# Pool queue between the first row gather and the expert loop: accumulator gather order and pacing of the list scatters

A Trainium2 kernel in raw Bass, reviewed for correctness before it was run.

## The reference

~~~python
import numpy as np
import jax
import jax.numpy as jnp
def _softmax(x, axis=-1):
    return jax.nn.softmax(x, axis=axis)
def _gelu(x):
    return jax.nn.gelu(x, approximate=True)
def _silu(x):
    return jax.nn.silu(x)
def _sigmoid(x):
    return jax.nn.sigmoid(x)
def _layernorm(x, axis=-1, eps=1e-05):
    m = jnp.mean(x, axis=axis, keepdims=True)
    v = jnp.var(x, axis=axis, keepdims=True)
    return (x - m) / jnp.sqrt(v + eps)
def _scatter_add(tgt, idx, src, axis=0):
    return tgt.at[idx].add(src)
def _segment_sum(src, seg, n):
    return jax.ops.segment_sum(src, seg, n)
kernel_name = 'mk_flamingo_gated_d1_seqx_r4_ab3ac4'
def setup_inputs(seed: int=0):
    np.random.seed(seed)
    _w = jnp.asarray
    def _rec_inputs():
        import jax
        import jax.numpy as jnp
        _rk = jax.random.key(seed)
        x = -7.109e-05 + 0.9999 * jax.random.normal(jax.random.fold_in(_rk, 1), (4, 512, 512), jnp.float32)
        _lenS = 512 - jax.random.randint(jax.random.fold_in(_rk, 7), (4,), 0, max(1, 512 // 4) + 1, jnp.int32)
        _lenS2 = 512 - jax.random.randint(jax.random.fold_in(_rk, 8), (4,), 0, max(1, 512 // 4) + 1, jnp.int32)
        _ctx_2048P = jax.random.normal(jax.random.fold_in(_rk, 11), (4, 16, 512), jnp.float32)
        _ctx_2048c = jax.random.dirichlet(jax.random.fold_in(_rk, 511), 0.3 * jnp.ones((16,), jnp.float32), (4, 512))
        _ctx_2048t = jnp.einsum('bsk,bkd->bsd', _ctx_2048c, _ctx_2048P)
        _ctx_2048t = _ctx_2048t * jax.lax.rsqrt(jnp.mean(jnp.square(_ctx_2048t)) + 1e-12) * 0.953939
        ctx_2048 = -3.05549e-07 + 0.0199987 * (_ctx_2048t + 0.3 * jax.random.normal(jax.random.fold_in(_rk, 611), (4, 512, 512), jnp.float32))
        _g = jax.random.normal(jax.random.fold_in(_rk, 9001), (2, 1), jnp.float32)
        _g = jnp.sign(_g) * jnp.maximum(jnp.abs(_g), 1.0) + (_g == 0) * 1.0
        g_xattn = _g[0]
        g_ffn = _g[1]
        return (x, ctx_2048, g_xattn, g_ffn)
    x, ctx_2048, g_xattn, g_ffn = _rec_inputs()
    def _L0_xattn_setup():
        import jax, jax.numpy as jnp
        import numpy as np
        FP8_MAX = 448.0
        ACT_EPS = 0.0001
        W_EPS = 1e-06
        BLK = 128
        def quant_dequant_act_1x128(x):
            E, M, K = x.shape
            xb = x.reshape(E, M, K // BLK, BLK)
            amax = jnp.max(jnp.abs(xb), axis=-1, keepdims=True)
            safe = jnp.maximum(amax, ACT_EPS)
            q = (xb * (FP8_MAX / safe)).astype(jnp.float8_e4m3fn)
            return (q.astype(jnp.float32) * (safe / FP8_MAX)).reshape(E, M, K)
        def quant_dequant_weight_128x128(w):
            E, N, K = w.shape
            wb = w.reshape(E, N // BLK, BLK, K // BLK, BLK)
            amax = jnp.max(jnp.abs(wb), axis=(2, 4), keepdims=True)
            safe = jnp.maximum(amax, W_EPS)
            q = (wb * (FP8_MAX / safe)).astype(jnp.float8_e4m3fn)
            return (q.astype(jnp.float32) * (safe / FP8_MAX)).reshape(E, N, K)
        key = jax.random.key(seed)
        kx, kw = jax.random.split(key)
        E, M, K, N = (8, 1024, 512, 512)
        x = jax.random.normal(kx, (E, M, K), dtype=jnp.float32)
        weight = jax.random.normal(kw, (E, N, K), dtype=jnp.float32) * 0.02
        return {'x': x, 'weight': weight}
    _L0_xattn_all = _L0_xattn_setup()
    _L0_xattn_in = {k: v for k, v in _L0_xattn_all.items() if k in ()}
    del _L0_xattn_all
    def _L0_ffn_setup():
        import jax, jax.numpy as jnp
        import numpy as np
        import math
        D_MODEL = 512
        D_FF = 2048
        NUM_EXPERTS = 8
        TOP_K = 2
        CAPACITY_FACTOR = 1.25
        BATCH, SEQ = (4, 512)
        def _moe_forward(x, Wg, w1, w2):
            B, T, d = x.shape
            S = B * T
            E, K = (NUM_EXPERTS, TOP_K)
            C = math.ceil(CAPACITY_FACTOR * S * K / E)
            xr = x.reshape(S, d)
            probs = jax.nn.softmax(xr @ Wg, axis=-1)
            gate_vals, expert_idx = jax.lax.top_k(probs, K)
            flat_e = expert_idx.reshape(-1)
            oh = jax.nn.one_hot(flat_e, E, dtype=jnp.int32)
            pos = jnp.sum((jnp.cumsum(oh, axis=0) - 1) * oh, axis=1)
            kept = pos < C
            i = jnp.arange(S * K)
            slot = i % K * S + i // K
            sentinel = S * K
            pos_w = jnp.where(kept, pos, C)
            dispatch_mask = jnp.full((E, C), sentinel, dtype=jnp.int32)
            dispatch_mask = dispatch_mask.at[flat_e, pos_w].set(slot.astype(jnp.int32), mode='drop')
            combine_weights = (gate_vals * kept.reshape(S, K)).T
            dispatched = xr[dispatch_mask.reshape(-1) % S].reshape(E, C, d)
            h = jax.nn.relu(jnp.einsum('ecd,edf->ecf', dispatched, w1))
            expert_out = jnp.einsum('ecf,efd->ecd', h, w2)
            rerouted = jnp.zeros((S * K + 1, d), dtype=expert_out.dtype)
            rerouted = rerouted.at[dispatch_mask.reshape(-1)].set(expert_out.reshape(-1, d))
            rerouted = rerouted[:-1].reshape(K, S, d)
            out = jnp.einsum('ks,ksm->sm', combine_weights, rerouted)
            return out.reshape(B, T, d)
        key = jax.random.key(seed)
        k1, k2, k3, k4 = jax.random.split(key, 4)
        x = jax.random.normal(k1, (BATCH, SEQ, D_MODEL), dtype=jnp.float32)
        Wg = jax.random.normal(k2, (D_MODEL, NUM_EXPERTS), dtype=jnp.float32) * 0.02
        w1 = jax.random.normal(k3, (NUM_EXPERTS, D_MODEL, D_FF), dtype=jnp.float32) * 0.02
        w2 = jax.random.normal(k4, (NUM_EXPERTS, D_FF, D_MODEL), dtype=jnp.float32) * 0.02
        return {'x': x, 'Wg': Wg, 'w1': w1, 'w2': w2}
    _L0_ffn_all = _L0_ffn_setup()
    _L0_ffn_in = {k: v for k, v in _L0_ffn_all.items() if k in ('Wg', 'w1', 'w2')}
    del _L0_ffn_all
    return {'x': x, 'ctx_2048': ctx_2048, 'g_xattn': g_xattn, 'g_ffn': g_ffn, 'L0_ffn_Wg': _L0_ffn_in['Wg'], 'L0_ffn_w1': _L0_ffn_in['w1'], 'L0_ffn_w2': _L0_ffn_in['w2']}
def reference(x, ctx_2048, g_xattn, g_ffn, L0_ffn_Wg, L0_ffn_w1, L0_ffn_w2):
    import jax
    import jax.numpy as jnp
    def _L0_xattn_ref(x, weight):
        import jax, jax.numpy as jnp
        import numpy as np
        FP8_MAX = 448.0
        ACT_EPS = 0.0001
        W_EPS = 1e-06
        BLK = 128
        def quant_dequant_act_1x128(x):
            E, M, K = x.shape
            xb = x.reshape(E, M, K // BLK, BLK)
            amax = jnp.max(jnp.abs(xb), axis=-1, keepdims=True)
            safe = jnp.maximum(amax, ACT_EPS)
            q = (xb * (FP8_MAX / safe)).astype(jnp.float8_e4m3fn)
            return (q.astype(jnp.float32) * (safe / FP8_MAX)).reshape(E, M, K)
        def quant_dequant_weight_128x128(w):
            E, N, K = w.shape
            wb = w.reshape(E, N // BLK, BLK, K // BLK, BLK)
            amax = jnp.max(jnp.abs(wb), axis=(2, 4), keepdims=True)
            safe = jnp.maximum(amax, W_EPS)
            q = (wb * (FP8_MAX / safe)).astype(jnp.float8_e4m3fn)
            return (q.astype(jnp.float32) * (safe / FP8_MAX)).reshape(E, N, K)
        xq = quant_dequant_act_1x128(x)
        wq = quant_dequant_weight_128x128(weight)
        return jnp.einsum('emk,enk->emn', xq, wq)
    def _L0_ffn_ref(x, Wg, w1, w2):
        import jax, jax.numpy as jnp
        import numpy as np
        import math
        D_MODEL = 512
        D_FF = 2048
        NUM_EXPERTS = 8
        TOP_K = 2
        CAPACITY_FACTOR = 1.25
        BATCH, SEQ = (4, 512)
        def _moe_forward(x, Wg, w1, w2):
            B, T, d = x.shape
            S = B * T
            E, K = (NUM_EXPERTS, TOP_K)
            C = math.ceil(CAPACITY_FACTOR * S * K / E)
            xr = x.reshape(S, d)
            probs = jax.nn.softmax(xr @ Wg, axis=-1)
            gate_vals, expert_idx = jax.lax.top_k(probs, K)
            flat_e = expert_idx.reshape(-1)
            oh = jax.nn.one_hot(flat_e, E, dtype=jnp.int32)
            pos = jnp.sum((jnp.cumsum(oh, axis=0) - 1) * oh, axis=1)
            kept = pos < C
            i = jnp.arange(S * K)
            slot = i % K * S + i // K
            sentinel = S * K
            pos_w = jnp.where(kept, pos, C)
            dispatch_mask = jnp.full((E, C), sentinel, dtype=jnp.int32)
            dispatch_mask = dispatch_mask.at[flat_e, pos_w].set(slot.astype(jnp.int32), mode='drop')
            combine_weights = (gate_vals * kept.reshape(S, K)).T
            dispatched = xr[dispatch_mask.reshape(-1) % S].reshape(E, C, d)
            h = jax.nn.relu(jnp.einsum('ecd,edf->ecf', dispatched, w1))
            expert_out = jnp.einsum('ecf,efd->ecd', h, w2)
            rerouted = jnp.zeros((S * K + 1, d), dtype=expert_out.dtype)
            rerouted = rerouted.at[dispatch_mask.reshape(-1)].set(expert_out.reshape(-1, d))
            rerouted = rerouted[:-1].reshape(K, S, d)
            out = jnp.einsum('ks,ksm->sm', combine_weights, rerouted)
            return out.reshape(B, T, d)
        return _moe_forward(x, Wg, w1, w2)
    x = x + jnp.tanh(g_xattn[0]) * _L0_xattn_ref(_layernorm(x, axis=-1), ctx_2048)
    x = x + jnp.tanh(g_ffn[0]) * _L0_ffn_ref(_layernorm(x, axis=-1), L0_ffn_Wg, L0_ffn_w1, L0_ffn_w2)
    return x
_drawn_inputs = setup_inputs
def setup_inputs(seed=0):
    import zlib
    import numpy as np
    out = dict(_drawn_inputs(seed))
    spreads = {}
    factors = {}
    for name, (base, spread) in spreads.items():
        noise = np.random.default_rng([zlib.crc32(name.encode()), seed]).standard_normal(out[name].shape)
        drawn = base * np.exp(spread * noise) if base else spread * noise
        out[name] = jnp.asarray(drawn.astype(out[name].dtype))
    for name, factor in factors.items():
        out[name] = (out[name] * factor).astype(out[name].dtype)
    return out
~~~

## The kernel before

This version passed the check below.

Parts that the change does not touch are left out, as marked.

~~~python
from contextlib import ExitStack
import concourse.bass as bass
from concourse import mybir
F32 = mybir.dt.float32
F16 = mybir.dt.float16
BF16 = mybir.dt.bfloat16
I32 = mybir.dt.int32
ALU = mybir.AluOpType
ACT = mybir.ActivationFunctionType
X = mybir.AxisListType.X
P = 128
B, T, D = 4, 512, 512
E, F = 8, 2048
S = B * T
C = 640
MT = T // P
NT = S // P
KD = D // P
NF = F // P
NS = C // P
WIDE = 512
FULL = WIDE // P
REST = C - WIDE
PART = 32
PARTS = REST // PART
ORDER = [0, 1, FULL, 2, 3]
EPS = 1e-5
FP8_MAX = 448.0
ACT_EPS, W_EPS = 1e-4, 1e-6
EXPONENT = 0x7F800000
SNAP = 2.0 ** 20 * (1.0 + 2.0 ** -6)
SNAP_MIN = 1.5 * 2.0 ** 14 * (1.0 + 2.0 ** -6)
JC = KD * MT
GROUPS = ((0, 8), (8, 12), (12, 16))
NORMS = ((0, 4), (4, 8), (8, 12), (12, 15), (15, 16))
FIRST_KEPT = 6
W_TOP = 32.0
NORM_TOP = 1024.0
W_LEAST = 2.0 ** -100
GATE_SCALE = 2.0 ** 14
SKIP = 4096.0
def need(eng, sem, value):
    if not isinstance(value, int) or value > 0:
        eng.wait_ge(sem, value)
def alone(eng, sem):
    eng.sem_inc(sem, 1)
class Chain:
    def __init__(self, eng, sem, base, steps):
        self.eng, self.sem, self.base, self.steps, self.n = eng, sem, base, steps, 0
    def step(self, ins):
        ins.then_inc(self.sem, 1)
        self.n += 1
        self.eng.wait_ge(self.sem, self.base + self.n)
    def end(self):
        assert self.n == self.steps, (self.n, self.steps)
def build(nc, x, ctx_in, g_xattn, g_ffn, wg, w1, w2, out, xsplit, lists):
    with ExitStack() as stack:
        def sb(name, shape, dt):
            return stack.enter_context(nc.sbuf_tensor(name, shape, dt))
        def ps(name, shape, dt):
            return stack.enter_context(nc.psum_tensor(name, shape, dt))
        def sem(name):
            return stack.enter_context(nc.semaphore(name))
        x_t = x.rearrange("b (m p) d -> p (b m) d", p=P)
        ctx_t = ctx_in.rearrange("b (k p) n -> b p k n", p=P)
        out_t = out.rearrange("b (m p) d -> b p m d", p=P)
        out_rows = out.rearrange("b t d -> (b t) d")
        xsplit_t = xsplit.rearrange("(b m p) c -> b p m c", p=P, m=MT)
        w1_t = w1.rearrange("e (k p) f -> e p k f", p=P)
        w2_t = w2.rearrange("e (f p) d -> e p f d", p=P)
        lists_t = lists.rearrange("(e s p) c -> e p s c", p=P, s=NS)
        lists_flat = lists.rearrange("(p r) c -> p (r c)", p=P)
        wg_t = wg.rearrange("(k p) e -> p k e", p=P)
        w1_stage = sb("w1_stage", [P, KD, F], F32)
        w2_stage = sb("w2_stage", [P, NF, D], F32)
        w1_split = sb("w1_split", [P, 2, KD, F], F16)
        KB = 256
        region = sb("region", [P, 102 * KB], F32)
        def cut(start_kib, kib, dt=F32):
            piece = region[:, start_kib * KB:(start_kib + kib) * KB]
            return piece if dt == F32 else piece.bitcast(dt)
        w2_split = cut(0, 32, F16).rearrange("p (h f d) -> p h f d", h=2, f=NF)
        hidden = cut(32, 32, F16).rearrange("p (h f c) -> p h f c", h=2, f=NF)
        hidden_rest = cut(64, 8, F16).rearrange("p (h f r c) -> p h f r c", h=2, r=PARTS, f=NF)
        rest_rows = cut(64, 8, F16).rearrange("p (h n) -> p h n", h=2)[:, :, 0:NF * PART]
        xT = cut(72, 10, F16).rearrange("p (j c) -> p j c", j=2 * KD)
        x_slots = cut(82, 10, F16).rearrange("p (s c) -> p s c", s=NS)
        acc = cut(92, 10).rearrange("p (s d) -> p s d", s=NS)
        x_all = cut(0, 32).rearrange("p (i d) -> p i d", i=NT)
        xq = [cut(40, 8), cut(32, 8)]
        ctx_late = [cut(48, 8), cut(56, 8)]
        xqT_odd = cut(64, 8)
        xn = cut(72, 8).rearrange("p (m d) -> p m d", m=MT)
        xn_split = cut(80, 8, F16).rearrange("p (m h d) -> p m h d", m=MT, h=2)
        xnT = cut(88, 8).rearrange("p (m k t) -> p m k t", m=MT, k=KD)
        logits, prob, chosen, pos = (
            cut(96, 2)[:, j * NT * E:(j + 1) * NT * E].rearrange("p (i e) -> p i e", i=NT) for j in range(4))
        small = cut(98, 4)
        ident32 = small[:, 0:P]
        ones32 = small[:, P:2 * P]
        c_most_diag = small[0:JC, 2 * P:2 * P + JC]
        c_most = small[0:JC, 2 * P + JC:2 * P + JC + 1]
        c_deq, c_up, x_deq, x_up = (
            small[:, 3 * P + j * B * JC:3 * P + (j + 1) * B * JC].rearrange("p (b j) -> p b j", b=B) for j in range(4))
        c_all, x_top, x_safe = (small[:, 5 * P + j * JC:5 * P + (j + 1) * JC] for j in range(3))
        c_top = small[:, 6 * P:6 * P + JC]
        warm = small[:, 7 * P:7 * P + 2]
        rooms = w1_split[:, :, :, :].rearrange("p h k f -> p (h k f)").bitcast(F32)
        def room(start_kib, kib, dt=F32):
            piece = rooms[:, start_kib * KB:(start_kib + kib) * KB]
            return piece if dt == F32 else piece.bitcast(dt)
        xqT = [room(0, 8), xqT_odd]
        x_mag = room(8, 4, BF16)
        unread = room(28, 4, BF16)
        c_mag = [room(12, 4, BF16), room(16, 4, BF16)]
        w2_rooms = w2_stage[:, :, :].rearrange("p f d -> p (f d)")
        ctx = [w2_rooms[:, 0:8 * KB], w2_rooms[:, 8 * KB:16 * KB]] + ctx_late
        ident16 = sb("ident16", [P, P], F16)
        before = sb("before", [P, P], F16)
        ones16 = sb("ones16", [P, P], F16)
        lower_e = sb("lower_e", [P, E, E], F32)
        slot_iota = sb("slot_iota", [P, C], F16)
        wg_sb = sb("wg_sb", [P, KD, E], F32)
        gains = sb("gains", [P, 2], F32)
        tanhs = sb("tanhs", [P, 2], F32)
        bn = sb("bn", [P, MT, 6], F32)
        mv = sb("mv", [P, MT, 2], F32)
        neg_mean = sb("neg_mean", [P, 2, MT], F32)
        var_eps = sb("var_eps", [P, 2, MT], F32)
        std = sb("std", [P, 2, MT], F32)
        std2 = sb("std2", [P, MT], F32)
        rstd = sb("rstd", [P, MT], F32)
        bn2 = sb("bn2", [P, 2, MT, 6], F32)
        mv2 = sb("mv2", [P, NT, 2], F32)
        shift = sb("shift", [P, NT], F32)
        var_eps2 = sb("var_eps2", [P, NT], F32)
        std_b = sb("std_b", [P, NT], F32)
        std2_b = sb("std2_b", [P, NT], F32)
        rstd_b = sb("rstd_b", [P, NT], F32)
        squares = sb("squares", [P, 2, KD], F32)
        norms = sb("norms", [P, 2], F32)
        chosen16 = sb("chosen16", [P, NT, E], F16)
        loads = sb("loads", [P, E], I32)
        row_a = sb("row_a", [P, NT], F32)
        codes = sb("codes", [P, NT, E], F32)
        first_code = sb("first_code", [P, E], F32)
        marks = sb("marks", [P, NT, 3], F16)
        notes = sb("notes", [P, 2, NT, 2], F32)
        goals = sb("goals", [P, 2, NT], I32)
        code_of = sb("code_of", [P, 2, NT], F32)
        unused = sb("unused", [P, 2, NT], F32)
        zeros = sb("zeros", [P, 2 * E * C // P], F32)
        here_gates = sb("here_gates", [P, 2, NT, E], F32)
        entries = sb("entries", [P, NS, 2], F32)
        slot_now = sb("slot_now", [P, NT], F32)
        found = sb("found", [P, NS, 3], F32)
        empty = sb("empty", [P, NS], F32)
# ... lines 158 to 177 left out
        def products(f):
            return mm1[0][:, f % 2, :]
        rest1 = mm1[1][:, 0, :].rearrange("p (f c) -> p f c", f=NF)
        rest1_flat = mm1[1][:, 0, :]
# ... lines 182 to 189 left out
        def rest_piece(h, c):
            if c == 0:
                return rest_rows[:, h, :].rearrange("p (f c) -> p f c", f=NF)
            return hidden_rest[:, h, :, c, :]
        def group_of(i):
            return [i0 <= i < i1 for i0, i1 in GROUPS].index(True)
        def norm_of(i):
            return [i0 <= i < i1 for i0, i1 in NORMS].index(True)
        def logits_of(g):
            return late_logit_ps if g == 2 else logit_ps
        def xqT_of(b):
            return xqT[b % 2].rearrange("p (m k t) -> p m k t", m=MT, k=KD)
        xT_banks = [xT_ps, mm2[0][:, :].bitcast(F16).rearrange("p (j t) -> p j t", j=2 * KD)]
        spare_ps = xT_ps[:, :, :].rearrange("p j t -> p (j t)").bitcast(F32)
# ... lines 204 to 209 left out
        def first_onehot(i):
            if i < FIRST_KEPT:
                return cut(32, 8, F16)[:, i * C:(i + 1) * C]
            return cut(48, 16, F16)[:, (i - FIRST_KEPT) * C:(i - FIRST_KEPT + 1) * C]
        found_ps = marks_ps[:, 0:NS * 3].rearrange("p (s c) -> p s c", s=NS)
        names = """consts_in w1_in0 w1_in1 w1_in2 w1_in3 w2_in0 w2_in1
        w2_in2 w2_in3 rows_out split_out const_base consts tanh_ready prep
        var1 std1_ready centred x_up_ready x_mag_ready x_rounded xT_turned xqT_ready
        ctop ctop_turned ctop_diag ctop_all c_kept c_up_ready c_mag_ready c_rounded
# ... lines 219 to 221 left out
        peak1_in peak1_out peak2_in peak2_out scale1_ready scale2_ready scaling
        peaked now_ready w1_hi w1_lo w2_hi w2_lo mm1_done hidden_hi hidden_done mm2_done combined
        turned_slots sp_passed rest_first rest_turned rest_kept rest_more rest_hi rest_lo rest2_done rest2_read rest_sum""".split()
        q = {n: sem(n) for n in names}
# ... lines 226 to 238 left out
        FIND_STEPS, SCALE_STEPS = 2, 3
        WF = NF // KD
        block = stack.enter_context(nc.Block())
        @block.sync
        def _(sp):
# ... lines 244 to 262 left out
            def store_rows(b):
                sp.wait_ge(q["rows_new"], (b + 1) * MT)
                sp.dma_start(out_t[b], x_all[:, b * MT:(b + 1) * MT, :]).then_inc(q["rows_out"], 16)
            load_w1(0, None)
            sp.wait_ge(q["prod_done"], 2 * MT)
            load_w2(0, None)
            for b in range(B):
                store_split(b, 0)
                store_split(b, 1)
                store_rows(b)
            def turn_slots(n):
                sp.wait_ge(q["mm1_done"], n * NF)
                alone(sp, q["sp_passed"])
                for s in range(NS):
                    if s == FULL:
                        sp.wait_ge(q["rest_first"], n)
                        alone(sp, q["sp_passed"])
                        sp.wait_ge(q["rest_more"], n * (PARTS - 1))
                        alone(sp, q["sp_passed"])
                    sp.wait_ge(x_got[s], 16 * n + 16)
                    alone(sp, q["sp_passed"])
                    sp.dma_start_transpose(xT[:, :, s * P:(s + 1) * P], x_slots[:, s, :]).then_inc(xT_in[s], 16)
            sp.wait_ge(x_got[FULL], 16)
            sp.dma_start_transpose(xT[:, :, FULL * P:NS * P], x_slots[:, FULL, :]).then_inc(xT_in[FULL], 16)
            with nc.sync.Fori(0, E - 1) as e:
                load_w1(e + 1, e * KD)
                load_w2(e + 1, e * NF)
                turn_slots(e + 1)
        @block.gpsimd
        def _(pool):
            pool.dma_start(wg_sb[:, :, :], wg_t).then_inc(q["consts_in"], 16)
            pool.dma_start(gains[:, 0:1], g_xattn.unsqueeze(0).broadcast_to([P, 1])).then_inc(q["consts_in"], 16)
            pool.dma_start(gains[:, 1:2], g_ffn.unsqueeze(0).broadcast_to([P, 1])).then_inc(q["consts_in"], 16)
            for t, v in ((ident32, 0.0), (ident16, 0.0), (before, 0.0), (ones16, 1.0), (ones32, 1.0), (lower_e, 0.0),
                         (warm, 1.0), (zeros, 0.0)):
                last = nc.gpsimd.memset(t[:], v)
            last.then_inc(q["const_base"], 1)
            pool.wait_ge(q["const_base"], 1)
            pool.dma_start(lists_flat, zeros[:, :]).then_inc(q["zeros_in"], 16)
            for t in (ident32, ident16):
                nc.gpsimd.affine_select(out=t[:, :], in_=t[:, :], compare_op=ALU.not_equal, fill=1.0, base=0,
                                        pattern=[[-1, P]], channel_multiplier=1)
            nc.gpsimd.affine_select(out=before[:, :], in_=before[:, :], compare_op=ALU.is_ge, fill=1.0, base=0,
                                    pattern=[[-1, P]], channel_multiplier=1)
            nc.gpsimd.affine_select(out=lower_e[:, :, :], in_=lower_e[:, :, :], compare_op=ALU.is_ge, fill=1.0,
                                    base=0, pattern=[[-1, E], [1, E]], channel_multiplier=0)
            nc.gpsimd.iota(slot_iota[:, :], [[1, C]], base=1, channel_multiplier=0,
                           allow_small_or_imprecise_dtypes=True)
            nc.gpsimd.iota(first_code[:, :], [[C, E]], base=0, channel_multiplier=0,
                           allow_small_or_imprecise_dtypes=True)
            nc.gpsimd.iota(notes[:, :, :, 0], [[0, 2], [P, NT]], base=1, channel_multiplier=1,
                           allow_small_or_imprecise_dtypes=True)
            nc.gpsimd.iota(marks[:, :, 0], [[P, NT]], base=1, channel_multiplier=1,
                           allow_small_or_imprecise_dtypes=True).then_inc(q["consts"], 1)
            def by_blocks(b, scales):
                parts = ctx[b].rearrange("p (j n) -> p j n", n=P)
                return nc.gpsimd.tensor_tensor(parts, parts, scales.unsqueeze(2).broadcast_to([P, JC, P]), ALU.mult)
            def context_up(b):
                pool.wait_ge(q["c_up_ready"], b + 1)
                by_blocks(b, c_up[:, b, :]).then_inc(c_upped[b], 1)
            def context_down(b):
                pool.wait_ge(q["c_rounded"], b + 1)
                by_blocks(b, c_deq[:, b, :]).then_inc(c_ready[b], 1)
            def rows_by_blocks(b, scales):
                parts = xq[b % 2].rearrange("p (j n) -> p j n", n=P)
                return nc.gpsimd.tensor_tensor(parts, parts, scales.unsqueeze(2).broadcast_to([P, MT * KD, P]), ALU.mult)
            def rows_up(b):
                pool.wait_ge(q["x_up_ready"], b + 1)
                rows_by_blocks(b, x_up[:, b, :]).then_inc(x_upped[b], 2)
            def rows_down(b):
                pool.wait_ge(q["x_rounded"], 2 * b + 2)
                rows_by_blocks(b, x_deq[:, b, :]).then_inc(xq_ready[b], MT)
            def low_rows(b):
                pool.wait_ge(q["xn_hi"], 2 * b + 2)
                nc.gpsimd.tensor_tensor(xn_split[:, :, 1, :], xn[:, :, :], xn_split[:, :, 0, :],
                                        ALU.subtract).then_inc(split_ready[b], 2)
            def low_half(b, h):
                half = slice(2 * h, 2 * h + 2)
                pool.wait_ge(q["xn_hi"], 2 * b + h + 1)
                nc.gpsimd.tensor_tensor(xn_split[:, half, 1, :], xn[:, half, :], xn_split[:, half, 0, :],
                                        ALU.subtract).then_inc(split_ready[b], 1)
            nc.gpsimd.tensor_tensor(warm[:, 0:1], warm[:, 1:2], warm[:, 1:2], ALU.mult)
            context_up(1)
            context_down(0)
            context_up(2)
            context_down(1)
            context_down(2)
            context_up(3)
            low_rows(0)
            context_down(3)
            low_rows(1)
            low_rows(2)
            low_half(3, 0)
            low_half(3, 1)
            def weight_peak(j, n):
                pool.wait_ge(q[f"peak{j + 1}_in"], n)
                alone(pool, q["pool_passed"])
                nc.gpsimd.partition_all_reduce(peak_all[:, j:j + 1], peak[:, j:j + 1], P,
                                               bass.bass_isa.ReduceOp.max).then_inc(q[f"peak{j + 1}_out"], 1)
            def gather_x(n, first=False):
                pool.wait_ge(q["idx_ready"], n + 1)
                if not first:
                    for s in range(NS):
                        pool.wait_ge(xT_in[s], 16 * n)
                alone(pool, q["pool_passed"])
                for s in range(NS):
                    pool.indirect_dma_start(
                        x_slots[:, s, :], None, xsplit,
                        bass.IndirectOffsetOnAxis(ap=row_next[:, s:s + 1], axis=0)).then_inc(x_got[s], 16)
            def gather_acc():
                for s in range(NS):
                    pool.indirect_dma_start(
                        acc[:, s, :], None, out_rows,
                        bass.IndirectOffsetOnAxis(ap=row_next[:, s:s + 1], axis=0)).then_inc(acc_got[s], 16)
            def scatter(e, s):
                pool.wait_ge(q["combined"], e * NS + ORDER.index(s) + 2)
                alone(pool, q["pool_passed"])
                pool.indirect_dma_start(
                    out_rows, bass.IndirectOffsetOnAxis(ap=back_now[:, s:s + 1], axis=0), acc[:, s, :], None,
                    bounds_check=S - 1, oob_is_err=False).then_inc(rows_back[s], 16)
            pool.wait_ge(q["split_out"], 32 * B)
            gather_x(0, first=True)
            pool.wait_ge(q["zeros_in"], 16)
            pool.wait_ge(q["notes_ready"], 1)
            for i in range(NT):
                for w in range(2):
                    pool.indirect_dma_start(
                        lists, bass.IndirectOffsetOnAxis(ap=goals[:, w, i:i + 1], axis=0), notes[:, w, i, :], None,
                        bounds_check=E * C - 1, oob_is_err=False).then_inc(q["lists_out"], 16)
            pool.wait_ge(q["rows_out"], 16 * B)
            gather_acc()
            pool.wait_ge(q["lists_out"], 16 * 2 * NT)
            with nc.gpsimd.Fori(0, E - 1) as e:
                pool.dma_start(entries[:, :, :], lists_t[e + 1]).then_inc(q["entries_in"], 16)
                weight_peak(0, e + 1)
                gather_x(e + 1)
                scatter(e, ORDER[0])
                weight_peak(1, e + 1)
                for s in ORDER[1:]:
                    scatter(e, s)
                for s in range(NS):
                    pool.wait_ge(rows_back[s], 16 * e + 16)
                    alone(pool, q["pool_passed"])
                gather_acc()
            for s in ORDER:
                scatter(E - 1, s)
            for s in range(NS):
                pool.wait_ge(rows_back[s], 16 * E)
        @block.tensor
        def _(pe):
            def turn_tops(b):
                pe.wait_ge(q["ctop"], b + 1)
                need(pe, q["c_kept"], b)
                if b == 0:
                    pe.wait_ge(q["consts"], 1)
                pe.transpose(tops_ps, c_top, ident32[:, :]).then_inc(q["ctop_turned"], 1)
            def spread_tops(b):
                pe.wait_ge(q["ctop_diag"], b + 1)
                pe.matmul(spread_ps, ones32[0:JC, :], c_most_diag, start=True, stop=True).then_inc(q["ctop_all"], 1)
            def turn_x(b, ms=range(MT)):
                for m in ms:
                    i = b * MT + m
                    pe.wait_ge(xq_ready[b], m + 1)
                    need(pe, q["xqT_ready"], i - 1)
                    for k in range(KD):
                        mm = pe.transpose(turn_xs[m % 2][:, k, :], xq[b % 2][:, (m * KD + k) * P:(m * KD + k + 1) * P],
                                          ident32[:, :])
                    mm.then_inc(q["xT_turned"], 1)
            def attend(b, ms=range(MT)):
                for m in ms:
                    i = b * MT + m
                    pe.wait_ge(q["xqT_ready"], i + 1)
                    pe.wait_ge(c_ready[b], 1)
                    need(pe, q["prod_read"], i - len(prod) + 1)
                    for k in range(KD):
                        mm = pe.matmul(prod[i % len(prod)], xqT_of(b)[:, m, k, :], ctx[b][:, k * T:(k + 1) * T],
                                       start=(k == 0), stop=(k == KD - 1))
                    mm.then_inc(q["prod_done"], 1)
            def turn_norm(b, ms=range(MT)):
                for m in ms:
                    i = b * MT + m
                    pe.wait_ge(q["xn_ready"], i + 1)
                    if i == 0:
                        pe.wait_ge(q["sums_read"], 1)
                    need(pe, q["xnT_ready"], i - 1)
                    for k in range(KD):
                        mm = pe.transpose(turn_ns[m % 2][:, k, :], xn[:, m, k * P:(k + 1) * P], ident32[:, :])
                    mm.then_inc(q["xnT_turned"], 1)
            def router(b, ms=range(MT)):
                for m in ms:
                    i = b * MT + m
                    g = group_of(i)
                    if g == 2:
                        pe.wait_ge(q["xqT_ready"], NT)
                    else:
                        pe.wait_ge(q["c_kept"], B)
                        need(pe, q["logits_read"], min(g, 2))
                    pe.wait_ge(q["xnT_ready"], i + 1)
                    if i == 0:
                        pe.wait_ge(q["consts_in"], 48)
                    for k in range(KD):
                        mm = pe.matmul(logits_of(g)[:, i, :], xnT[:, m, k, :], wg_sb[:, k, :],
                                       start=(k == 0), stop=(k == KD - 1))
                    mm.then_inc(q["logits_done"], 1)
            def sums(j):
                pe.wait_ge(q["squared"], (j + 1) * KD)
                pe.matmul(sums_ps[j], ones32, squares[:, j, :], start=True, stop=True).then_inc(q["summed"], 1)
            def place(g):
                pe.wait_ge(q["chosen_ready"], g + 1)
                if g == 0:
                    pe.wait_ge(q["xqT_ready"], NT)
                else:
                    pe.wait_ge(q["place_read"], g)
                for j in range(*GROUPS[g]):
                    pe.matmul(place_ps[:, j, :], before[:, :], chosen16[:, j, :], start=(j == 0), stop=False,
                              skip_group_check=True)
                    mm = pe.matmul(place_ps[:, j + 1:NT + 1, :], ones16[:, :],
                                   chosen16[:, j:j + 1, :].broadcast_to([P, NT - j, E]), start=False,
                                   stop=(j == NT - 1), skip_group_check=True)
                mm.then_inc(q["placed"], 1)
            def find_rows(i0, i1):
                for i in range(i0, i1):
                    if i == 0:
                        pe.wait_ge(q["sums_read"], 2)
                    pe.wait_ge(q["onehot_ready"], i + 1)
                    for s in range(NS):
                        mm = pe.matmul(found_ps[:, s, 0:1], first_onehot(i)[:, s * P:(s + 1) * P], marks[:, i, 0:1],
                                       start=(i == 0 and s == 0), stop=(i == NT - 1), skip_group_check=True)
                    mm.then_inc(q["found_done"], 1)
            def find_gates():
                pe.wait_ge(q["first_list"], 1)
                pe.wait_ge(q["rows_found"], 1)
                for i in range(NT):
                    for s in range(NS):
                        mm = pe.matmul(found_ps[:, s, 1:3], first_onehot(i)[:, s * P:(s + 1) * P], marks[:, i, 1:3],
                                       start=False, stop=(i == NT - 1), skip_group_check=True)
                mm.then_inc(q["gates_found"], 1)
            def turn_slots(s, into):
                pe.wait_ge(x_got[s], 16)
                if s >= 2:
                    pe.wait_ge(xT_in[s - 2], 16)
                for j in range(2 * KD):
                    mm = pe.transpose(into[:, j, :], x_slots[:, s, j * P:(j + 1) * P], ident16[:, :])
                mm.then_inc(q["turned_slots"], 1)
            def keep_busy(n):
                pe.wait_ge(q["sums_read"], 2)
# ... lines 509 to 597 left out
            PASSES = ((0, 0), (0, 1), (1, 0))
# ... lines 599 to 609 left out
            def first_rows():
                wide = F // PARTS
                for k in range(KD):
                    for wh, xh in PASSES:
                        for g in range(PARTS):
                            mm = pe.matmul(rest1_flat[PART * g:PART * (g + 1), :], xT[:, xh * KD + k, WIDE:WIDE + PART],
                                           w1_split[:, wh, k, wide * g:wide * (g + 1)],
                                           start=(k == 0 and wh + xh == 0), stop=(k == KD - 1 and wh == 1))
                return mm
            def turn_rows():
                for hh in range(2):
                    for j in range(NF // PARTS):
                        mm = pe.transpose(rest_turns[:, hh, j, :], rest_rows[:, hh, P * j:P * (j + 1)], ident16[:, :])
                return mm
            def second(e, s, last, first=0, end=NF, extra=None):
                if first == 0:
# ... lines 626 to 680 left out
            def expert(e, last):
# ... lines 682 to 684 left out
                for f in range(NF):
                    pe.wait_ge(q["hidden_done"], e * NF + f + 1)
                    for k in range(KD):
                        for wh, xh in PASSES:
                            mm = pe.matmul(products(f), w1_split[:, wh, k, f * P:(f + 1) * P], xT[:, xh * KD + k, 0:WIDE],
                                           start=(k == 0 and wh + xh == 0), stop=(k == KD - 1 and wh == 1))
                    mm.then_inc(q["mm1_done"], 1)
                    if f == 1:
                        load = pe.value_load(loads[0:1, bass.ds(e, 1)], min_val=0, max_val=S)
# ... lines 694 to 710 left out
        def _(act):
            def x_tile(b, m):
                return x_all[:, b * MT + m, :]
            def split_w1(n, k):
                act.wait_ge(q["scale1_ready"], n + 1)
# ... lines 716 to 723 left out
            def centre(b):
                act.wait_ge(q["var1"], b + 1)
                nc.scalar.activation(std[:, b % 2, :], var_eps[:, b % 2, :], ACT.Sqrt).then_inc(q["std1_ready"], 1)
                need(act, q["xT_turned"], (b - 1) * MT)
                for m in range(MT):
                    last = nc.scalar.activation(xq[b % 2][:, m * D:(m + 1) * D], x_tile(b, m), ACT.Identity,
                                                bias=neg_mean[:, b % 2, m:m + 1])
                last.then_inc(q["centred"], 1)
            def by_parts(b, ms, scales):
                for j in range(ms[0] * KD, (ms[-1] + 1) * KD):
                    last = nc.scalar.activation(xq[b % 2][:, j * P:(j + 1) * P], xq[b % 2][:, j * P:(j + 1) * P], ACT.Copy,
                                                scale=scales[:, b, j:j + 1])
                return last
            def up(b, h):
                act.wait_ge(q["x_up_ready"], b + 1)
                by_parts(b, range(2 * h, 2 * h + 2), x_up).then_inc(x_upped[b], 1)
            def row_mag(b, h):
                need(act, q["x_rounded"], 2 * (b - 1) + h + 1)
                act.wait_ge(x_upped[b], h + 1)
                half = slice(2 * h * D, (2 * h + 2) * D)
                nc.scalar.activation(x_mag[:, half], xq[b % 2][:, half], ACT.Abs, scale=SNAP).then_inc(q["x_mag_ready"], 1)
            def context_by_blocks(b, scales):
                for j in range(JC):
                    block = ctx[b][:, j * P:(j + 1) * P]
                    last = nc.scalar.activation(block, block, ACT.Copy, scale=scales[:, b, j:j + 1])
                return last
            def context_up(b):
                act.wait_ge(q["c_up_ready"], b + 1)
# ... lines 752 to 755 left out
            def context_mag(b):
                act.wait_ge(c_upped[b], 1)
                need(act, q["c_rounded"], b - 1)
                nc.scalar.activation(c_mag[b % 2], ctx[b], ACT.Abs, scale=SNAP).then_inc(q["c_mag_ready"], 1)
            def down(b, ms):
# ... lines 761 to 763 left out
            def copy_turned(b, ms):
                for m in ms:
                    need(act, q["prod_done"], (b - 2) * MT + m + 1)
                    act.wait_ge(q["xT_turned"], b * MT + m + 1)
                    nc.scalar.activation(xqT_of(b)[:, m, :, :], turn_xs[m % 2], ACT.Copy).then_inc(q["xqT_ready"], 1)
            def square(j, k):
                act.wait_ge((w1_in, w2_in)[j][k], 16)
                need(act, q["squared"], j * KD + k)
                data = (w1_stage[:, k, :], w2_stage[:, WF * k:WF * (k + 1), :].rearrange("p f d -> p (f d)"))[j]
                nc.scalar.activation(unread, data, ACT.Square, accum_out=squares[:, j, k:k + 1]).then_inc(q["squared"], 1)
# ... lines 774 to 783 left out
            def normalise(b, ms):
                for m in ms:
                    i = b * MT + m
                    act.wait_ge(q["norm_scale"], norm_of(i) + 1)
                    if b > 0:
                        act.wait_ge(split_ready[b - 1], m // 2 + 1)
                    need(act, q["xnT_turned"], (b - 1) * MT + m + 1)
                    nc.scalar.activation(xn[:, m, :], x_tile(b, m), ACT.Identity, bias=shift[:, i:i + 1],
                                         scale=rstd_b[:, i:i + 1]).then_inc(q["xn_ready"], 1)
            def copy_norm(b, ms):
                for m in ms:
                    need(act, q["logits_done"], (b - 1) * MT + m + 1)
                    act.wait_ge(q["xnT_turned"], b * MT + m + 1)
                    nc.scalar.activation(xnT[:, m, :, :], turn_ns[m % 2], ACT.Copy).then_inc(q["xnT_ready"], 1)
            def halve(b, h):
                need(act, q["split_out"], 32 * b)
                half = slice(2 * h, 2 * h + 2)
                act.wait_ge(q["xn_ready"], b * MT + 2 * h + 2)
# ... lines 802 to 937 left out
            def expert(e, last):
                for f in range(NF):
                    act.wait_ge(q["mm1_done"], e * NF + f + 1)
                    nc.scalar.activation(hidden[:, 0, f, 0:WIDE], products(f), ACT.Relu).then_inc(q["hidden_hi"], 1)
                    if f == 0:
# ... lines 943 to 967 left out
        def _(dve):
            V = nc.vector
# ... lines 970 to 974 left out
            def x_tile(b, m):
                return x_all[:, b * MT + m, :]
            def over(ap, n):
                return ap.unsqueeze(len(ap.shape)).broadcast_to(list(ap.shape) + [n])
            def blocks(ap):
                return ap.rearrange("p (j d) -> p j d", d=P)
            def refine(ch, var, start, work, result):
                ch.step(V.reciprocal(work, start))
# ... lines 983 to 987 left out
            def row_stats(b):
# ... lines 989 to 994 left out
                prep.step(last)
                need(dve, q["centred"], b - 1)
                V.tensor_scalar(neg_mean[:, b % 2, :], mv[:, :, 0], -1.0, None, ALU.mult)
                V.tensor_scalar(var_eps[:, b % 2, :], mv[:, :, 1], EPS, None, ALU.add).then_inc(q["var1"], 1)
# ... lines 999 to 1012 left out
            def context_top(b):
                dve.wait_ge(ctx_in_sem[b], 16)
                need(dve, q["ctop_turned"], b)
                V.tensor_reduce(c_top, blocks(ctx[b]), X, ALU.max, apply_absolute_value=True).then_inc(q["ctop"], 1)
            def context_most(b):
# ... lines 1018 to 1037 left out
            def snap_back(data, mag):
                return V.scalar_tensor_tensor(data, mag, SNAP_MIN, data, ALU.max, ALU.subtract)
            def round_context(b):
                dve.wait_ge(q["c_mag_ready"], b + 1)
# ... lines 1042 to 1105 left out
            def peak_w1(n, i):
                if i % (NF // KD) == 0:
                    dve.wait_ge(w1_in[i // (NF // KD)], 16 * n + 16)
                part = w1_stage[:, i // (NF // KD), :].rearrange("p (j f) -> p j f", j=NF // KD)[:, i % (NF // KD), :]
                return V.tensor_reduce(top1[:, i:i + 1], part, X, ALU.max, apply_absolute_value=True)
            def peak_w2(n, k):
                dve.wait_ge(w2_in[k], 16 * n + 16)
                return V.tensor_reduce(top2[:, k:k + 1], w2_stage[:, WF * k:WF * (k + 1), :].rearrange(
                    "p f d -> p (f d)"), X, ALU.max, apply_absolute_value=True)
            def low_w1(n, k):
# ... lines 1116 to 1368 left out
_INS = ["x", "ctx_2048", "g_xattn", "g_ffn", "L0_ffn_Wg", "L0_ffn_w1", "L0_ffn_w2"]
def kernel(**inputs):
# ... lines 1371 to 1375 left out
    for name in _INS:
        a = np.ascontiguousarray(np.swapaxes(inputs[name], 1, 2) if name == "ctx_2048" else inputs[name])
        arrays["in_" + name] = a
        args.append(nc.dram_tensor("in_" + name, a.shape, mybir.dt.from_np(a.dtype), kind="ExternalInput").ap())
    args.append(nc.dram_tensor("out_0", (B, T, D), F32, kind="ExternalOutput").ap())
    args.append(nc.dram_tensor("x_split", (S, 2 * D), F16, kind="Internal").ap())
    args.append(nc.dram_tensor("lists", (E * C, 2), F32, kind="Internal").ap())
    build(nc, *args)
    return run(nc, [arrays], core_ids=[0]).results[0]["out_0"]
~~~

## The change

The 32 small indirect scatters that write the slot lists of the later experts were issued in one burst, and the gather of the first expert's accumulator rows queued behind them. The change issues `gather_acc()` straight after `gather_x(0, first=True)`, once the residual rows are stored. The scatters are then spread over the first expert's first matmul. Four go out freely, and the rest follow `mm1_done` at about three scatters for every two column blocks, capped at `NF` so that all belong to expert 0.

~~~diff
--- before.py
+++ after.py
@@ -38,8 +38,9 @@
 NORM_TOP = 1024.0
 W_LEAST = 2.0 ** -100
 GATE_SCALE = 2.0 ** 14
 SKIP = 4096.0
+FREE_NOTES = 4
 def need(eng, sem, value):
     if not isinstance(value, int) or value > 0:
         eng.wait_ge(sem, value)
 def alone(eng, sem):
@@ -379,19 +380,22 @@
                 alone(pool, q["pool_passed"])
                 pool.indirect_dma_start(
                     out_rows, bass.IndirectOffsetOnAxis(ap=back_now[:, s:s + 1], axis=0), acc[:, s, :], None,
                     bounds_check=S - 1, oob_is_err=False).then_inc(rows_back[s], 16)
+            def note_after(j):
+                return (j - FREE_NOTES) * 2 // 3 + 1
             pool.wait_ge(q["split_out"], 32 * B)
             gather_x(0, first=True)
+            pool.wait_ge(q["rows_out"], 16 * B)
+            gather_acc()
             pool.wait_ge(q["zeros_in"], 16)
             pool.wait_ge(q["notes_ready"], 1)
             for i in range(NT):
                 for w in range(2):
+                    need(pool, q["mm1_done"], min(NF, note_after(2 * i + w)))
                     pool.indirect_dma_start(
                         lists, bass.IndirectOffsetOnAxis(ap=goals[:, w, i:i + 1], axis=0), notes[:, w, i, :], None,
                         bounds_check=E * C - 1, oob_is_err=False).then_inc(q["lists_out"], 16)
-            pool.wait_ge(q["rows_out"], 16 * B)
-            gather_acc()
             pool.wait_ge(q["lists_out"], 16 * 2 * NT)
             with nc.gpsimd.Fori(0, E - 1) as e:
                 pool.dma_start(entries[:, :, :], lists_t[e + 1]).then_inc(q["entries_in"], 16)
                 weight_peak(0, e + 1)
~~~

## The check

The check is the build for the chip, then a run in the instruction-level simulator with its race detector on. The run must end, and the outputs must be finite and agree with the reference within bounds. The ways it can end:

A. it passes
B. a data race: two accesses to the same memory (SBUF, PSUM or DRAM) that nothing orders, a PSUM bank conflict among them
C. a semaphore race: a wait that different increments can meet, or an increment or clear that is not ordered with a wait and can change what the wait sees
D. deadlock or hang: instructions wait on each other for ever, whether the build finds the cycle, the simulator stops, or the run times out
E. NaN or inf turns up in an output or on the way
F. wrong values: finite, but they differ from the reference by more than the check allows
G. a read of memory that was never written or still holds another tile's data, or an access out of bounds
H. the build refuses the kernel: no space, an operand or instruction that the hardware rules do not allow, or a check of the builder such as low-precision accumulation
I. the chip stops the program with an error

## The review, before the run

**Pacing counts.** `note_after(j)` gives -2, -1, -1, 0 for j = 0..3, and `need` skips those. It gives 1 at j = 4 and 5, 2 at j = 6, 16 at j = 27 and 19 at j = 31. `min(NF, ...)` caps it at 16. PE increments `mm1_done` once per `f`, so expert 0 supplies exactly 16. Only PE increments it, and the other visible waits use rising totals (`n * NF`, `e * NF + f + 1`). No semaphore race appears here.

**Scatter completion.** There are still 32 scatters of 16 each, and `lists_out` is still awaited at `16 * 2 * NT` before `lists_t[e + 1]` is read. `zeros_in` still precedes the scatters. Safe.

**Deadlock.** The last five scatters now wait for the whole of expert 0's first matmul. Only then does Pool load `entries` and run `weight_peak(0, 1)`. If DVE waited for `entries_in` or `peak1_out` inside expert 0's `f` loop, `hidden_done` would stop and PE would never reach 16. That code is not shown. `peak_w1` has 16 pieces, which suits one per `f`, so `peak1_in` probably comes at the end of the loop. Pool takes `gather_x(e + 1)` after that peak. This is a moderate risk.

**DRAM source of the gather.** `gather_acc` reads `out_rows` behind `rows_out >= 16 * B`, which moved with it. `row_next` is covered by `idx_ready >= 1` inside `gather_x`. The first scatter into `out_rows` still comes later on Pool, behind `combined`. Safe.

**SBUF destination of the gather.** This place deserves the least trust. `acc = cut(92, 10)` has five slots of 2 KiB:
- Slots 0 and 1 cover 92..96 KiB, the upper half of `xnT`.
- Slot 2 covers 96..98 KiB, exactly `logits, prob, chosen, pos` from `cut(96, 2)`, which are four pieces of 0.5 KiB.
- Slots 3 and 4 cover 98..102 KiB, which is `small` with `ident32` and `ones32`.

Before the change, `pool.wait_ge(q["notes_ready"], 1)` stood ahead of `gather_acc()`. Every DVE read that feeds `notes` and `goals` was therefore ordered before the DMA writes to `acc`. Now that wait comes after the gather. What remains in front is `split_out`, `idx_ready >= 1` and `rows_out`.

`split_out` and `rows_out` concern the norm and residual stores and say nothing about the later routing arithmetic. `idx_ready` covers only what DVE did before it published expert 0's rows.

The `xnT` and `ones32` uses are covered. The logits precede the choice, and `find_rows` waits for `sums_read >= 2`. PE reads of `small` were not ordered by `notes_ready` in the passing version either, unless DVE waited for them.

The note arithmetic is different. `codes`, `code_of`, `here_gates` and `goals` must come from `chosen` and `prob`. `here_gates` spans all `NT` tiles, which suggests one pass over every token near the end.

The kernel splits `find_rows` from `find_gates` so that the row indices come out early. That makes it likely that DVE publishes `idx_ready` first and builds the notes during the x gather. In that order DVE reads `prob` or `chosen` while the DMA into `acc[:, 2, :]` may write the same bytes. By the Trainium skill's DMA page, a DMA is ordered only by waits around it. Pool's later `notes_ready` wait cannot order a DMA already issued. Safety would need DVE to finish those reads before `idx_ready`, and no visible line shows that.

**Shapes, dtypes, numerics.** The DMA operands are unchanged, and no new memory or operand form appears. If the overwrite landed early, gates or list goals would also be wrong, but the race detector should report first.

Chances: A 0.36, B 0.45, C 0.02, D 0.11, E 0.01, F 0.02, G 0.01, H 0.01, I 0.01.
Forecast: B.

## The result

The version failed with a data race.

~~~text
RaceCondition: Single-core race (core 0)
READ(region) without proper synchronization with prior op WRITE(region) that updates acc_got2 to 16, but this READ only waited on acc_got2 >= 0. The prior op is SDMA packets on SWDGE queue 0 (qPoolDynamic) engines 0,1,2,3,4,5,6,7,8,9,10,11,12,13,14,15 (#11 on engine 0).
Prior Instruction I-266 :  PL DMACopy out=[dt.float32@region_set+24576:[[26112, 128], [1, 512]]] in=[dt.float32@out_0_set:[[512, 2048], [1, 512]], dt.int32@row_next_set+2:[[5, 128], [1, 1]], R[Pool_last_index_264]] queue=qPoolDynamic mode=Copy oob_is_err=True cce_op=AluOpType.bypass single_packet=False ant_dge_precooked=False  update:S[acc_got2]+=16
Current Instruction I-4181 : DVE TensorTensor wait:S[prep]>=151 out=[dt.float32@here_gates_set:[[256, 128], [1, 128]]] in=[dt.float32@here_gates_set:[[256, 128], [1, 128]], dt.float32@region_set+24704:[[26112, 128], [1, 128]]] op=AluOpType.mult  update:S[prep]++1
~~~

## The repair

A later version passed the same check. Against the failing version:

~~~diff
--- before.py
+++ after.py
@@ -379,22 +379,22 @@
                 pool.wait_ge(q["combined"], e * NS + ORDER.index(s) + 2)
                 alone(pool, q["pool_passed"])
                 pool.indirect_dma_start(
                     out_rows, bass.IndirectOffsetOnAxis(ap=back_now[:, s:s + 1], axis=0), acc[:, s, :], None,
                     bounds_check=S - 1, oob_is_err=False).then_inc(rows_back[s], 16)
             def note_after(j):
                 return (j - FREE_NOTES) * 2 // 3 + 1
             pool.wait_ge(q["split_out"], 32 * B)
             gather_x(0, first=True)
+            pool.wait_ge(q["zeros_in"], 16)
+            pool.wait_ge(q["notes_ready"], 1)
             pool.wait_ge(q["rows_out"], 16 * B)
             gather_acc()
-            pool.wait_ge(q["zeros_in"], 16)
-            pool.wait_ge(q["notes_ready"], 1)
             for i in range(NT):
                 for w in range(2):
                     need(pool, q["mm1_done"], min(NF, note_after(2 * i + w)))
                     pool.indirect_dma_start(
                         lists, bass.IndirectOffsetOnAxis(ap=goals[:, w, i:i + 1], axis=0), notes[:, w, i, :], None,
                         bounds_check=E * C - 1, oob_is_err=False).then_inc(q["lists_out"], 16)
             pool.wait_ge(q["lists_out"], 16 * 2 * NT)
             with nc.gpsimd.Fori(0, E - 1) as e:
                 pool.dma_start(entries[:, :, :], lists_t[e + 1]).then_inc(q["entries_in"], 16)
~~~

## Why

**The fault.** `acc` and the router's tables share bytes of `region`. The cut `acc = cut(92, 10)` starts at float 92 × 256 = 23552 and gives each slot `s` 512 floats. `acc[:, 2, :]` therefore covers floats 24576 to 25087. The tables `logits, prob, chosen, pos` come from `cut(96, 2)`, which starts at 96 × 256 = 24576. Each takes `NT * E` = 128 floats, so `prob` covers 24704 to 24831, inside slot 2.

The tool's message gives the same numbers. The write is a DMA from the Pool queue to `region_set+24576`, 512 floats per partition, from `out_0` with indices from `row_next_set+2`, raising `acc_got2`. That is the `s` = 2 copy of `gather_acc`. The read is a VectorE multiply of `here_gates` by 128 floats at `region_set+24704`, which is `prob`.

**The order of events.** In the passing version, Pool ran `pool.wait_ge(q["notes_ready"], 1)`, then the scatters, then `gather_acc()`. By its name, `notes_ready` is raised once the notes are built; the line that raises it is left out. That increment stood between the reads of `prob` and the DMA that overwrites it.

The change put `gather_acc()` ahead of that wait. After Pool's earlier work, three waits were left in front of it. Two of them, `split_out` and `rows_out`, count stores of normalised and residual rows. The third, `idx_ready` inside `gather_x(0, first=True)`, says that expert 0's row indices exist. None of them orders the gate multiply.

In the simulator the gather preceded the multiply. The multiply waits only on its own chain (`S[prep]>=151`) and has seen `acc_got2 >= 0`, so nothing orders the pair and the detector stops. A wait on `acc_got2` would not have helped, because VectorE wants the old contents of `prob`. What is needed is that the DMA starts after the read.

**The repair.** Moving `pool.wait_ge(q["notes_ready"], 1)` ahead of `gather_acc()` is the line that fits the fault. Pool cannot issue the DMA until `notes_ready` has been raised. The repaired version passed with the race detector on. This is a cure: the overwrite now has a true predecessor. It also keeps the gather ahead of the scatters.

`pool.wait_ge(q["zeros_in"], 16)` moved along with it. It guards the zero fill of `lists`, which `gather_acc` does not touch, so by the code it has no part in this race. The two waits were moved together, so no run separates them.

The pacing through `note_after` and `mm1_done` is the same in the failing and the repaired version. It is not the cause, and the repaired run ended, so it does not deadlock there.

**Not settled.** The lines that build `here_gates` and raise `notes_ready` are left out. That the multiply precedes the increment is inferred from the two passing versions. The detector stopped at one pair, so it does not show whether `chosen`, `pos` or the `small` area under slots 3 and 4 raced too. It also does not show whether bytes of `prob` had already changed when they were read.

## On a chip

Yes, if the gathered rows land before the multiply: `prob` would then hold residual rows in place of probabilities, and the gates and everything weighted by them would be wrong, with nothing in the code to raise an error. This rests on the overlap computed from the code and on the Trainium skill's page "DMA: Bandwidth & Descriptors", by which ordering around a DMA comes from semaphore waits; how often the timing would go wrong on a chip is not shown.

## The review in hindsight

The forecast was right, and so was the place. The deciding step was to map the `acc` slots onto the other cuts of `region` and find that slot 2 covers "exactly `logits, prob, chosen, pos`". The review then listed which waits still stood ahead of the moved `gather_acc()`. It named `prob` and `acc[:, 2, :]`, the two sides of the tool's message, and rightly said that a later `notes_ready` wait cannot order a DMA already issued.

That VectorE publishes `idx_ready` before it finishes the gates was an inference from the split of `find_rows` and `find_gates`, and the review marked it as one. The deadlock it kept open was closed by the repaired run, which has the same pacing. There is no real flaw.

## What to carry to other kernels

When a DMA is issued earlier in a queue, list every wait it has jumped over and ask what each one protected, including the old contents of the bytes the DMA overwrites. A wait written for one consumer (`notes_ready`, for the scatters) may also be the only thing that orders a later overwrite of a shared region. Where buffers are cut from one region, compute the float offsets of the moved destination against every other cut, and check that some wait still in front can be met only after the last access to each overlap has finished.
